# A change to a kernel

A Trainium2 kernel in Tile for eight cores. Each change is traced through the code before it is run; then its result is given, and at the end why.

## The inputs

From the reference program:

~~~python
kernel_name = 'mk_prb_d1_jaxref_r8_0d6f52'
_drawn_inputs = setup_float32
def setup_float32(seed: int=0):
    np.random.seed(seed)
    _w = jnp.asarray
    def _L0_attn_setup():
        import jax, jax.numpy as jnp
        import numpy as np
        DIM_IN, DIM_K, DIM_V, N_QUERY = (128, 128, 128, 8)
        def _kaiming_uniform(key, shape):
            fan_in = shape[-2] if len(shape) > 1 else shape[-1]
            gain = 1.0 / np.sqrt(3.0)
            bound = gain * np.sqrt(3.0 / fan_in)
            return jax.random.uniform(key, shape, jnp.float32, -bound, bound)
        key = jax.random.key(0)
        kx, kq, kk, kv, ko = jax.random.split(key, 5)
        x = jax.random.normal(kx, (4, 256, DIM_IN), dtype=jnp.float32)
        proj_q = _kaiming_uniform(kq, (N_QUERY, DIM_IN, DIM_K))
        proj_k = _kaiming_uniform(kk, (DIM_IN, DIM_K))
        proj_v = _kaiming_uniform(kv, (DIM_IN, DIM_V))
        proj_o = _kaiming_uniform(ko, (N_QUERY, DIM_IN, DIM_V))
        return {'x': x, 'proj_q': proj_q, 'proj_k': proj_k, 'proj_v': proj_v, 'proj_o': proj_o}
    _L0_attn_in = _L0_attn_setup()
    def _L0_ffn_setup():
        import jax, jax.numpy as jnp
        import numpy as np
        A, M, H = (4, 128, 128)
        E, N = (8, 512)
        key = jax.random.key(0)
        kx, k1, k2 = jax.random.split(key, 3)
        x = jax.random.normal(kx, (A, M, H), dtype=jnp.float32)
        w1 = jax.random.normal(k1, (E, H, N), dtype=jnp.float32) * 0.02
        w2 = jax.random.normal(k2, (E, N, H), dtype=jnp.float32) * 0.02
        return {'x': x, 'w1': w1, 'w2': w2}
    _L0_ffn_in = _L0_ffn_setup()
    _d = {'L0_attn_x': _L0_attn_in['x'], 'L0_attn_proj_q': _L0_attn_in['proj_q'], 'L0_attn_proj_k': _L0_attn_in['proj_k'], 'L0_attn_proj_v': _L0_attn_in['proj_v'], 'L0_attn_proj_o': _L0_attn_in['proj_o'], 'L0_ffn_w1': _L0_ffn_in['w1'], 'L0_ffn_w2': _L0_ffn_in['w2']}
    _x0 = _d['L0_attn_x']
    _d['L0_attn_x'] = jax.random.normal(jax.random.fold_in(jax.random.key(0), 1), (8, 1024, 128), dtype=_x0.dtype)
    del _x0
    return _d
def setup_float32(seed=0):
    import zlib
    import numpy as np
    out = dict(_drawn_inputs(seed))
    spreads = {}
    factors = {}
    for name, (base, spread) in spreads.items():
        noise = np.random.default_rng([zlib.crc32(name.encode()), seed]).standard_normal(out[name].shape)
        drawn = base * np.exp(spread * noise) if base else spread * noise
        out[name] = jnp.asarray(drawn.astype(out[name].dtype))
    for name, factor in factors.items():
        out[name] = (out[name] * factor).astype(out[name].dtype)
    return out
def setup_inputs():
    return {k: jnp.asarray(v).astype(jnp.bfloat16) for k, v in setup_float32(0).items()}
~~~

## The kernel

This version passes the check below.

~~~python
from contextlib import ExitStack
import concourse.bass as bass
from concourse import mybir
from concourse.libnrt import PhysicalAddress, get_dma_mask_from_physical, logical_to_physical_core_id
from concourse.masks import make_identity
BF = mybir.dt.bfloat16
F32 = mybir.dt.float32
ACT = mybir.ActivationFunctionType
ALU = mybir.AluOpType
ET = mybir.EngineType
CORES = ("core_a", "core_b", "hbm")
NH = 8
NB = 8
CB = 2
NC = 5
CQ = CB * 128
SHIFT = 65.0
LIMIT = 125.0 ** 2
AX = mybir.AxisListType.X
GROUP = [list(range(8))]
def input_shard_spec():
    return {
        "L0_attn_x": (CORES, None, None),
        "L0_ffn_w1": (CORES, None, None),
        "L0_ffn_w2": (CORES, None, None),
    }
def kernel(tc, ins, outs):
    nc = tc.nc
    x = ins["L0_attn_x"][0].rearrange("(p j) d -> p j d", j=NB)
    wq, wk = ins["L0_attn_proj_q"], ins["L0_attn_proj_k"]
    wv, wo = ins["L0_attn_proj_v"], ins["L0_attn_proj_o"]
    w1, w2 = ins["L0_ffn_w1"][0], ins["L0_ffn_w2"][0]
    out = outs[0][:, :, :].rearrange("r (p j) d -> p r (j d)", j=NB)
    x_last = ins["L0_attn_x"][0].rearrange("(h i j) d -> i h j d", h=2, j=NB)
    out_last = outs[0][:, :, :].rearrange("r (h i j) d -> i r h (j d)", h=2, j=NB)
    with ExitStack() as ctx:
        const = ctx.enter_context(tc.sbuf_pool(name="const", bufs=1))
        ptp = ctx.enter_context(tc.sbuf_pool(name="ptp", bufs=5))
        small = ctx.enter_context(tc.sbuf_pool(name="small", bufs=4))
        ring = ctx.enter_context(tc.psum_pool(name="ring", bufs=1))
        def ctile(shape, dt, name):
            return const.tile(shape, dt, name=name)
        xt = ctile([128, NB, 128], BF, "xt")
        xr = ctile([128, 2, 128], BF, "xr")
        xl = ctile([128, 2, 128], BF, "xl")
        wk_t = ctile([128, 128], BF, "wk_t")
        wv_t = ctile([128, 128], BF, "wv_t")
        wo_t = ctile([128, 4, 2, 128], BF, "wo_t")
        wq_t = ctile([128, NH, 128], BF, "wq_t")
        w1_t = ctile([128, 512], BF, "w1_t")
        w2_t = ctile([128, 4, 128], BF, "w2_t")
        wor = wo[:, :, :].rearrange("(a two) d v -> a (two d) v", two=2).rearrange("a (p e) v -> p a e v", e=2)
        wqr = wq[:, :, :].rearrange("h d k -> d h k")
        nc.sync.dma_start(out=xt[:, 0:4], in_=x[:, 0:4])
        nc.scalar.dma_start(out=wv_t[:], in_=wv[:, :])
        nc.sync.dma_start(out=wo_t[:], in_=wor)
        nc.scalar.dma_start(out=xt[:, 4:8], in_=x[:, 4:8])
        nc.scalar.preload_act_table_set("natural_log_exp_and_others")
        nc.sync.dma_start(out=wk_t[:], in_=wk[:, :])
        nc.sync.dma_start(out=wq_t[:, 0:4], in_=wqr[:, 0:4])
        nc.sync.dma_start(out=wq_t[:, 4:8], in_=wqr[:, 4:8])
        for e in range(2):
            nc.gpsimd.dma_start(out=xr[64 * e:64 * e + 64], in_=x_last[:, :, 6 + e])
        nc.sync.dma_start(out=w1_t[:], in_=w1[:, :])
        nc.sync.dma_start(out=w2_t[:], in_=w2[:, :].rearrange("(c n) h -> n c h", n=128))
        warm = ctile([128, 512], BF, "warm")
        nc.vector.memset(warm[:], 0.0)
        eps_t = ctile([128, 1], F32, "eps_t")
        nc.vector.memset(eps_t[:], 1e-5)
        ident = ctile([128, 128], BF, "ident")
        make_identity(nc, ident[:])
        va = ctile([128, NB, NH, 130], BF, "va")
        nc.gpsimd.memset(va[:, :, :, 128:129], 1.0)
        ones = ctile([128, 1], BF, "ones")
        nc.vector.memset(ones[:], 1.0)
        mean_w = ctile([128, 1], BF, "mean_w")
        nc.vector.memset(mean_w[:], 1.0 / 128)
        xn = ctile([128, NB, 128], BF, "xn")
        xnT = ctile([128, NB, 128], BF, "xnT")
        xnTf = xnT[:].rearrange("p j t -> p (j t)")
        kT = ctile([128, NB, 128], BF, "kT")
        qT = ctile([128, NH, 1024], BF, "qT")
        sq = ctile([128, NH, 1024], BF, "sq")
        sqk = ctile([128, 1024], BF, "sqk")
        safe = ctile([128, 5], F32, "safe")
        good = ctile([128, 1], mybir.dt.int32, "good")
        xbar = ctile([128, 1], BF, "xbar")
        nkbar = ctile([128, 1], F32, "nkbar")
        yacc = ctile([128, NB, 128], F32, "yacc")
        yout = ctile([128, NB, 128], BF, "yout")
        every = ctile([128, 3, 8, CQ], BF, "every")
        every_last = ctile([64, 2, 8, CQ], BF, "every_last")
        woT = ctile([128, 1152], BF, "woT")
        bw = ctile([128, NH, 128], BF, "bw")
        ge = ctile([128, 128], BF, "ge")
        gall = ctile([128, 8, 128], BF, "gall")
        g_t = ctile([128, 128], BF, "g_t")
        def slot(dt=F32):
            turn[0] += 1
            tag = f"slot{turn[0] % 3}"
            return ring.tile([128, 1024], dt, name=tag, tag=tag)
        def acc_slot(dt=F32):
            turn[1] += 1
            tag = f"acc{turn[1] % 2}"
            return ring.tile([128, 512 if dt == F32 else 1024], dt, name=tag, tag=tag)
        turn = [0, 0]
        def flat(ap):
            return ap.rearrange("p a b -> p (a b)")
        cc = ctx.enter_context(tc.collective(replica_groups=GROUP, shared_outs=[gall[:], every[:], every_last[:]], sems=1 + NC))
        ctx.enter_context(tc.manual_schedule(engines={ET.PE, ET.Activation, ET.DVE, ET.SP, ET.Pool}))
        st = ctile([128, NB, 6], F32, "st")
        mv = ctile([128, NB, 2], F32, "mv")
        lnv = ctile([128, NB], F32, "lnv")
        rstd = ctile([128, NB], F32, "rstd")
        def stats(js):
            for j in js:
                nc.vector.bn_stats(st[:, j], xt[:, j])
        def aggr(js):
            for j in js:
                nc.vector.bn_aggr(mv[:, j], st[:, j])
        def deviation(js):
            sl = slice(js[0], js[-1] + 1)
            nc.scalar.activation(lnv[:, sl], mv[:, sl, 1], ACT.Ln, bias=eps_t[:])
            nc.scalar.activation(rstd[:, sl], lnv[:, sl], ACT.Exp, scale=-0.5)
        def apply(js, eng=None):
            for j in js:
                (eng or nc.vector).tensor_scalar(xn[:, j], xt[:, j], mv[:, j, 0:1], rstd[:, j:j + 1],
                                                 ALU.subtract, ALU.mult)
        def transposes(u, js, first=False):
            if first:
                xps[u] = acc_slot(BF)
            for j in js:
                i = j - 4 * u
                nc.tensor.transpose(xps[u][:, i * 128:(i + 1) * 128], xn[:, j], ident[:])
        def evac_transposes(u):
            nc.vector.tensor_copy(xnTf[:, u * 512:(u + 1) * 512], xps[u][:, 0:512])
        xps = {}
        def evac_to(eng, dst, src):
            if eng == "a":
                nc.scalar.copy(dst, src)
            else:
                nc.vector.tensor_copy(dst, src)
        def wo_transposes(u):
            ps = acc_slot(BF)
            if u == 0:
                nc.tensor.transpose(ps[:, 0:128], wv_t[:], ident[:])
            for i in range(4):
                nc.tensor.transpose(ps[:, 128 + i * 128:256 + i * 128], wo_t[:, 2 * u + i // 2, i % 2], ident[:])
            if u == 0:
                nc.scalar.copy(woT[:, 0:640], ps[:, 0:640])
            else:
                nc.scalar.copy(woT[:, 640:1152], ps[:, 128:640])
        def bw_half(u, ps):
            rhs = woT[:, 128 + u * 512:640 + u * 512].rearrange("v (a e p) -> v a p e", a=2, e=2)
            nc.tensor.matmul(ps[:, 0:512], woT[:, 0:128], rhs, start=True, stop=True)
            evac_to("v" if u else "a", flat(bw[:, 4 * u:4 * u + 4]), ps[:, 0:512])
        ps = slot()
        for i in range(7):
            nc.tensor.matmul(ps[:, 0:512], warm[:, 0:128], warm[:], start=True, stop=True)
        stats([0, 1])
        aggr([0, 1])
        deviation([0, 1])
        stats([2, 3])
        aggr([2, 3])
        deviation([2, 3])
        wo_transposes(0)
        wo_transposes(1)
        apply([1], nc.gpsimd)
        apply([0])
        kps = slot()
        nc.tensor.matmul(kps[:, 0:1], xn[:, 0], mean_w[:], start=True, stop=True)
        stats([4])
        apply([2, 3])
        nc.vector.tensor_copy(xbar[:], kps[:, 0:1])
        transposes(0, [0, 2, 3, 1], True)
        nc.tensor.matmul(kps[:, 1:2], wk_t[:], xbar[:], start=True, stop=True)
        stats([5, 6, 7])
        evac_transposes(0)
        nc.vector.tensor_scalar(nkbar[:], kps[:, 1:2], -1.0, None, ALU.mult)
        bw_half(0, slot())
        aggr([4, 5, 6, 7])
        deviation([4, 5, 6, 7])
        D = 3
        items = []
        def keys(u, ps, eng):
            nc.tensor.matmul(ps, wk_t[:], xnTf[:, u * 512:(u + 1) * 512], start=True, stop=True)
            if eng == "a":
                nc.scalar.activation(flat(kT[:, 4 * u:4 * u + 4]), ps, ACT.Identity, bias=nkbar[:])
            else:
                nc.vector.tensor_scalar(flat(kT[:, 4 * u:4 * u + 4]), ps, nkbar[:], None, ALU.add)
        def square(eng, dst, src):
            eng.tensor_tensor(dst, src, src, ALU.mult)
        def q_item(c, u, eng, sq_eng=None):
            def fill(ps):
                for i in range(4):
                    nc.tensor.matmul(ps[:, i * CQ:(i + 1) * CQ], wq_t[:, 4 * u + i],
                                     xnTf[:, c * CQ:(c + 1) * CQ] if c < 3 else
                                     flat(xl[:]),
                                     start=True, stop=True)
            def evac(ps):
                q = qT[:, 4 * u:4 * u + 4, c * CQ:(c + 1) * CQ]
                evac_to(eng, q, ps[:].rearrange("p (h q) -> p h q", h=4))
                if sq_eng:
                    square(sq_eng, sq[:, 4 * u:4 * u + 4, c * CQ:(c + 1) * CQ], q)
            items.append((fill, evac, None))
        def v_item(g, t, eng):
            def fill(ps):
                for i in range(4):
                    nc.tensor.matmul(ps[:, i * 256:(i + 1) * 256], xnT[:, 4 * t + i], flat(bw[:, 2 * g:2 * g + 2]),
                                     start=True, stop=True)
            def evac(ps):
                evac_to(eng, va[:, 4 * t:4 * t + 4, 2 * g:2 * g + 2, 0:128],
                        ps[:].rearrange("p (j h d) -> p j h d", j=4, h=2))
            items.append((fill, evac, None))
        def run(item):
            ps = slot()
            item[0](ps)
            item[1](ps)
        nm = ctile([128, 6], BF, "nm")
        nmax = ctile([128, 6], F32, "nmax")
        def norms(ps, col, blocks, at=0, start=True):
            groups = blocks if isinstance(blocks[0], list) else [blocks]
            spans = []
            for g in groups:
                for i, b in enumerate(g):
                    nc.tensor.matmul(ps[:, at + i:at + i + 1], b, ones[:], start=start, stop=True,
                                     skip_group_check=not start)
                spans.append((at, at + len(g)))
                at += len(g)
            for i, (lo, hi) in enumerate(spans):
                nc.vector.reduce_max(nm[:, col + i:col + i + 1], ps[:, lo:hi], axis=AX)
        def decide(ps, cols, at=0, start=True):
            n = len(cols)
            for i, c in enumerate(cols):
                nc.tensor.matmul(ps[:, at + i * 128:at + 128 + i * 128], nm[:, c:c + 1].to_broadcast([128, 128]),
                                 ident[:], start=start, stop=True, skip_group_check=not start)
            nc.vector.reduce_max(nmax[:, cols[0]:cols[-1] + 1],
                                 ps[:, at:at + n * 128].rearrange("p (k t) -> p k t", k=n), axis=AX)
        def verdict(k, q, key):
            nc.vector.tensor_scalar(safe[:, k:k + 1], nmax[:, q:q + 1], nmax[:, key:key + 1], LIMIT, ALU.mult, ALU.is_le)
        def q_squares(h0, h1, c):
            return [sq[:, h, q * 128:(q + 1) * 128] for h in range(h0, h1) for q in range(c * CB, (c + 1) * CB)]
        def larger_squares(c):
            cols = slice(c * CQ, (c + 1) * CQ)
            nc.vector.tensor_tensor(sq[:, 0:4, cols], sq[:, 0:4, cols], sq[:, 4:8, cols], ALU.max)
            nc.vector.tensor_tensor(sq[:, 0:2, cols], sq[:, 0:2, cols], sq[:, 2:4, cols], ALU.max)
        SPARE = CB * 129
        hooks = {}
        def bound_hooks(k, blocks, at, then):
            def last(acc):
                decide(acc, [k + 1], SPARE + 64, False)
                verdict(k, k + 1, 0)
            hooks[at] = lambda acc: norms(acc, k + 1, blocks, SPARE, False)
            hooks[then] = last
        accs = {}
        def blocks_of(c):
            return [2 * c, 2 * c + 1] if c < 3 else [c + 3]
        def s_item(h, c, s, pieces=1):
            state = {}
            blocks = blocks_of(c)
            w = 128 * len(blocks)
            kbs = range(s * 4, s * 4 + 4) if c < 3 else range(NB)
            def fill(ps):
                for i, kb in enumerate(kbs):
                    nc.tensor.matmul(ps[:, i * w:(i + 1) * w], kT[:, kb], qT[:, h, blocks[0] * 128:blocks[0] * 128 + w],
                                     start=True, stop=True)
            def evac(ps):
                state["pt"] = pt = ptp.tile([128, 1024], BF, name="pt", tag="pt")
                k = 4 if c > 1 else 3 if c else 2 if h >= 4 else s
                n = 1024 // pieces
                for i in range(pieces):
                    nc.scalar.activation(pt[:, i * n:(i + 1) * n], ps[:, i * n:(i + 1) * n], ACT.Exp, bias=-SHIFT,
                                         scale=1.0 if c > 2 or (c == 2 and h > D - 2) else safe[:, k:k + 1])
            def post():
                pt = state["pt"]
                if kbs[0] == 0:
                    accs[h, c] = slot() if (h, c) == (NH - 1, NC - 1) else acc_slot()
                acc = accs[h, c]
                for i, kb in enumerate(kbs):
                    for qb in range(len(blocks)):
                        nc.tensor.matmul(acc[:, qb * 129:(qb + 1) * 129], pt[:, i * w + qb * 128:i * w + (qb + 1) * 128],
                                         va[:, kb, h, 0:129], start=(kb == 0 and qb == 0),
                                         stop=(kb == NB - 1 and qb == len(blocks) - 1), skip_group_check=True)
                if (h, c, s) in hooks:
                    hooks[h, c, s](acc)
                if kbs[-1] == NB - 1:
                    finish(h, c)
            items.append((fill, evac, post))
        def ffn_fill(ps):
            for j in range(NB):
                nc.tensor.matmul(ps[:, j * 128:(j + 1) * 128], xnT[:, j] if j < 6 else xl[:, j - 6], g_t[:],
                                 start=True, stop=True)
        def ffn_item():
            def evac(ps):
                nc.vector.tensor_tensor(flat(yacc[:, 0:CB]), ps[:, 0:CQ], flat(yacc[:, 0:CB]), ALU.add)
                nc.vector.tensor_tensor(flat(yacc[:, CB:6]), ps[:, CQ:768], flat(xt[:, CB:6]), ALU.add)
                nc.vector.tensor_tensor(flat(yacc[:, 6:8]), ps[:, 768:1024], flat(xr[:]), ALU.add)
            items.append((ffn_fill, evac, None))
        def slow_path():
            kept = list(turn)
            turn[0] += 1
            turn[1] += 1
            ps = slot()
            ffn_fill(ps)
            nc.vector.tensor_tensor(flat(yacc[:, 0:6]), ps[:, 0:768], flat(xt[:, 0:6]), ALU.add)
            nc.vector.tensor_tensor(flat(yacc[:, 6:8]), ps[:, 768:1024], flat(xr[:]), ALU.add)
            m = ctile([128, 1], F32, "slow_m")
            r = ctile([128, 1], F32, "slow_r")
            pb = ctile([128, NB, 128], BF, "slow_p")
            pT = ctile([128, NB, 128], BF, "slow_pT")
            vh = ctile([128, NB, 130], BF, "slow_v")
            qh = ctile([128, 1024], BF, "slow_q")
            qb = ctile([128, 128], BF, "slow_qb")
            with tc.For_i(0, NH) as h:
                nc.vector.tensor_copy(vh[:, :, 0:129], va[:, :, bass.ds(h, 1), 0:129].rearrange("p k o d -> p k (o d)"))
                nc.vector.tensor_copy(qh[:], qT[:, bass.ds(h, 1), :].rearrange("p o q -> p (o q)"))
                with tc.For_i(0, NB) as b:
                    nc.vector.tensor_copy(qb[:], qh[:, bass.ds(b * 128, 128)])
                    turn[0] = kept[0] + 1
                    ps = slot()
                    for u in range(2):
                        nc.tensor.matmul(ps[:, u * 512:(u + 1) * 512], qb[:], flat(kT[:, 4 * u:4 * u + 4]),
                                         start=True, stop=True)
                    nc.vector.reduce_max(m[:], ps[:], axis=AX, negate=True)
                    nc.scalar.activation(flat(pb[:]), ps[:], ACT.Exp, bias=m[:])
                    pp = slot(BF)
                    for kb in range(NB):
                        nc.tensor.transpose(pp[:, kb * 128:(kb + 1) * 128], pb[:, kb], ident[:])
                    nc.vector.tensor_copy(flat(pT[:]), pp[:])
                    acc = acc_slot()
                    for kb in range(NB):
                        nc.tensor.matmul(acc[:, 0:129], pT[:, kb], vh[:, kb, 0:129],
                                         start=(kb == 0), stop=(kb == NB - 1))
                    nc.vector.reciprocal(r[:], acc[:, 128:129])
                    y = yacc[:, bass.ds(b, 1)].rearrange("p o d -> p (o d)")
                    nc.vector.scalar_tensor_tensor(y, acc[:, 0:128], r[:], y, ALU.mult, ALU.add)
            nc.vector.tensor_copy(yout[:, 0:2 * CB], yacc[:, 0:2 * CB])
            turn[:] = kept
            nc.gpsimd.memset(kT[:], 0.0)
            nc.gpsimd.memset(va[:, :, :, 0:128], 0.0)
        def finish(h, c):
            acc = accs.pop((h, c))
            blocks = blocks_of(c)
            n = len(blocks)
            rl = small.tile([128, CB], F32, name="rl", tag="rl")
            a = acc[:, 0:n * 129].rearrange("p (j d) -> p j d", j=n)
            nc.vector.reciprocal(rl[:, 0:n], a[:, :, 128])
            for i, b in enumerate(blocks):
                prev = xt[:, b] if c == 0 and h == 0 else yacc[:, b]
                nc.vector.scalar_tensor_tensor(yout[:, b] if h == NH - 1 else yacc[:, b],
                                               a[:, i, 0:128], rl[:, i:i + 1], prev, ALU.mult, ALU.add)
            if h == NH - 1 and c > 1:
                gather(c)
        def ffn_weights(ps):
            w1T = ctile([128, 4, 128], BF, "w1T")
            for c in range(4):
                nc.tensor.transpose(ps[:, c * 128:(c + 1) * 128], w1_t[:, c * 128:(c + 1) * 128], ident[:])
            nc.vector.tensor_copy(flat(w1T[:]), ps[:, 0:512])
            def second():
                ps = slot()
                for c in range(4):
                    nc.tensor.matmul(ps[:, 0:128], w1T[:, c], w2_t[:, c], start=(c == 0), stop=(c == 3))
                nc.vector.tensor_copy(ge[:], ps[:, 0:128])
                inc = cc.remote_dma_broadcast_einops(gall[:], ge[:], remote_sem=cc.sems[0], repeat="R p f -> S p R f")
                cc.wait_inc(cc.sems[0], inc, acquire=[gall[:]])
            def third():
                gs = ctile([128, 4, 128], F32, "gs")
                nc.gpsimd.tensor_tensor(gs[:], gall[:, 0:4], gall[:, 4:8], ALU.add)
                nc.gpsimd.tensor_tensor(gs[:, 0:2], gs[:, 0:2], gs[:, 2:4], ALU.add)
                nc.gpsimd.tensor_tensor(g_t[:], gs[:, 0], gs[:, 1], ALU.add)
            second.third = third
            return second
        def gather(c):
            cols = slice(c * CQ, (c + 1) * CQ)
            if c < 3:
                own = [(flat(yout[:, c * CB:(c + 1) * CB]), out[:, 0, cols], lambda r: every[:, c, r])]
                got, rest = every[:, c], out[:, 1:8, cols]
            else:
                last = slice(6 * 128, 8 * 128)
                got, rest = every_last[:, c - 3], out_last[:, 1:8, c - 3, last]
                own = []
                for e in range(2):
                    at = slice((6 + e) * 128, (7 + e) * 128)
                    own.append((yout[64 * e:64 * e + 64, c + 3], out_last[:, 0, c - 3, at],
                                lambda r, e=e: every_last[:, c - 3, r, e * 128:(e + 1) * 128]))
            for mine, place, _ in own:
                nc.sync.dma_start(out=place, in_=mine)
            for arm in tc.SwitchCoreId([ET.Pool, ET.SP], n=256):
                rank = arm.logical % 8
                phys = [logical_to_physical_core_id(arm.logical - rank + r, arm.node_id_4) for r in range(8)]
                root = [p for p in range(128) if physical(p, arm.node_id_4) == arm.logical - rank][0]
                masks = {}
                for r in range(1, 8):
                    p = [p for p in range(128) if physical(p, arm.node_id_4) == arm.logical - rank + r][0]
                    masks[r] = get_dma_mask_from_physical(p, root)
                if rank == 0:
                    total = sum(bin(m).count("1") for m in masks.values()) * len(own)
                    cc.wait_inc(cc.sems[1 + c], total, acquire=[got])
                    nc.sync.dma_start(out=rest, in_=got[:, 1:8])
                else:
                    pa = PhysicalAddress.from_phys(root, node_id=arm.node_id_4)
                    for mine, _, place in own:
                        cc.remote_dma(place(rank), mine, remote_sem=cc.sems[1 + c],
                                      pid=pa.pnc, routing_id=pa.rid, dma_engine_mask=masks[rank])
        def physical(p, node):
            from concourse.libnrt import physical_to_logical_core_id
            return physical_to_logical_core_id(p, node)
        def held(item):
            item()
            fill, evac, post = items.pop()
            ps = slot()
            fill(ps)
            return lambda: evac(ps), post
        keys(0, acc_slot()[:], "v")
        square(nc.gpsimd, sqk[:, 0:512], flat(kT[:, 0:4]))
        first_q, _ = held(lambda: q_item(0, 0, "a"))
        first_q()
        apply([4, 5, 6, 7])
        first_v, _ = held(lambda: v_item(0, 0, "a"))
        second_v, _ = held(lambda: v_item(1, 0, "a"))
        transposes(1, [4, 5, 6, 7], True)
        square(nc.vector, sq[:, 0:4, 0:CQ], qT[:, 0:4, 0:CQ])
        evac_transposes(1)
        first_v()
        second_v()
        s00, p00 = held(lambda: s_item(0, 0, 0))
        bps = acc_slot()
        norms(bps, 1, [[sqk[:, i * 128:(i + 1) * 128] for i in range(4)], q_squares(0, 4, 0)])
        keys(1, acc_slot()[:], "a")
        decide(bps, [1, 2], 128)
        verdict(0, 2, 1)
        third_v, _ = held(lambda: v_item(0, 1, "v"))
        s00()
        square(nc.gpsimd, sqk[:, 512:1024], flat(kT[:, 4:8]))
        s10, p10 = held(lambda: s_item(1, 0, 0))
        third_v()
        turn[1] += 1
        second = ffn_weights(acc_slot(BF))
        s10()
        s20, p20 = held(lambda: s_item(2, 0, 0))
        s20()
        turn[1] += 1
        norms(bps, 0, [sqk[:, 512 + i * 128:640 + i * 128] for i in range(4)], 64)
        p00()
        decide(bps, [0], 384)
        nc.vector.tensor_tensor(nmax[:, 0:1], nmax[:, 0:1], nmax[:, 1:2], ALU.max)
        verdict(1, 2, 0)
        s01, p01 = held(lambda: s_item(0, 0, 1))
        s01()
        p10()
        s11, p11 = held(lambda: s_item(1, 0, 1))
        s11()
        q4, _ = held(lambda: q_item(0, 1, "v", nc.gpsimd))
        q4()
        p01()
        v3, _ = held(lambda: v_item(1, 1, "a"))
        v3()
        p11()
        s21, p21 = held(lambda: s_item(2, 0, 1))
        s21()
        p20()
        items.append((None, None, p21))
        bound_hooks(2, q_squares(4, 8, 0), (2, 0, 1), (3, 0, 0))
        q_item(1, 0, "v", nc.gpsimd)
        s_item(3, 0, 0)
        v_item(2, 0, "a")
        s_item(3, 0, 1)
        v_item(2, 1, "v")
        long_from = len(items)
        s_item(4, 0, 0)
        q_item(1, 1, "v", nc.gpsimd)
        s_item(4, 0, 1)
        v_item(3, 0, "a")
        s_item(5, 0, 0)
        v_item(3, 1, "v")
        s_item(5, 0, 1)
        s_item(6, 0, 0)
        ffn_item()
        s_item(6, 0, 1)
        s_item(7, 0, 0)
        s_item(7, 0, 1)
        hooks[4, 0, 1] = lambda acc: larger_squares(1)
        bound_hooks(3, q_squares(0, 2, 1), (5, 0, 1), (6, 0, 0))
        nc.gpsimd.tensor_copy(xl[:].rearrange("p h (e i) -> p h e i", e=2),
                              xnT[:, 6:8].rearrange("p e (h i) -> p h e i", h=2))
        for h in range(NH):
            s_item(h, 1, 0)
            if h < 4:
                q_item(2 + h // 2, h % 2, "va"[h % 2], nc.gpsimd)
            s_item(h, 1, 1)
        bound_hooks(4, q_squares(0, 2, 2) + q_squares(0, 2, 3), (5, 1, 0), (6, 1, 0))
        hooks[3, 1, 0] = lambda acc: larger_squares(2)
        hooks[4, 1, 0] = lambda acc: larger_squares(3)
        more = hooks[6, 1, 0]
        def last_decision(acc):
            more(acc)
            nc.vector.tensor_reduce(safe[:, 4:5], safe[:], axis=AX, op=ALU.min)
            nc.vector.tensor_copy(good[:], safe[:, 4:5])
        hooks[6, 1, 0] = last_decision
        check_at = len(items) - 1 + D
        for h in range(NH):
            s_item(h, 2, 0)
            s_item(h, 2, 1)
        long_to = len(items)
        for c in (3, 4):
            for h in range(NH):
                s_item(h, c, 0, 2 if c == 4 and h == NH - 1 else 1)
        n = len(items)
        posted = 0
        for i in range(n + 2):
            if i < n and items[i][0]:
                fill, evac, _ = items[i]
                ps = slot()
                fill(ps)
                evac(ps)
            lag = 2 if i < long_from or i >= long_to else D
            while posted <= i - lag:
                if items[posted][2]:
                    items[posted][2]()
                posted += 1
            if i == check_at:
                ok = nc.values_load(good[0:1, 0:1], min_val=0, max_val=1)
                with tc.If(ok == 0, preferred_fallthrough_block=False):
                    slow_path()
                gather(0)
                gather(1)
            if i == 0:
                bw_half(1, slot())
            if i == 1:
                second()
            if i == 5:
                second.third()
~~~

## The check

Each version is built for the chip and then run in the instruction-level simulator with its race detector on. The run must end, and the outputs must be finite and agree with the reference within bounds. A version can fail by a data race, a semaphore race, a deadlock, NaN or inf, wrong values, a read of memory that it has not written, or a refusal by the build. The simulator fills memory that was never written with NaN and refuses most reads of bytes that still belong to an earlier tile. Tile gives a tile its slot at its first write; tiles of one tag take their slots in the order in which the code first writes them, while other ready work may be reordered; a deadlock over slots is found when the kernel is built. The race detector takes semaphore waits and drains, with what follows from them, as order. Queue order serves between TensorE's matmuls and transposes, except in the row-tile case below; on another engine it does not order a compute instruction's write after an earlier compute instruction's read, whatever the distance. It also counts as data races, when nothing orders them, two engines on one PSUM bank and 32-partition quadrant, reads included; two matmuls from different row tiles of one tiling mode into one bank and quadrant; and two Pool instructions in which different Q7 cores both read or both write the same 16 partitions, the cores being counted from each operand's start partition. A wait on an engine's compute instruction covers its earlier compute instructions. Most reads of SBUF or PSUM bytes last written under another tensor's name are refused, padding included.

## Change 1, to the kernel above

~~~diff
--- before.py
+++ after.py
@@ -82,7 +82,7 @@
         qT = ctile([128, NH, 1024], BF, "qT")
         sq = ctile([128, NH, 1024], BF, "sq")
         sqk = ctile([128, 1024], BF, "sqk")
-        safe = ctile([128, 5], F32, "safe")
+        safe = ctile([128, 6], F32, "safe")
         good = ctile([128, 1], mybir.dt.int32, "good")
         xbar = ctile([128, 1], BF, "xbar")
         nkbar = ctile([128, 1], F32, "nkbar")
@@ -216,8 +216,8 @@
             ps = slot()
             item[0](ps)
             item[1](ps)
-        nm = ctile([128, 6], BF, "nm")
-        nmax = ctile([128, 6], F32, "nmax")
+        nm = ctile([128, 7], BF, "nm")
+        nmax = ctile([128, 7], F32, "nmax")
         def norms(ps, col, blocks, at=0, start=True):
             groups = blocks if isinstance(blocks[0], list) else [blocks]
             spans = []
@@ -248,9 +248,9 @@
         hooks = {}
         def bound_hooks(k, blocks, at, then):
             def last(acc):
-                decide(acc, [k + 1], SPARE + 64, False)
-                verdict(k, k + 1, 0)
-            hooks[at] = lambda acc: norms(acc, k + 1, blocks, SPARE, False)
+                decide(acc, [k + 2], SPARE + 64, False)
+                verdict(k, k + 2, 1)
+            hooks[at] = lambda acc: norms(acc, k + 2, blocks, SPARE, False)
             hooks[then] = last
         accs = {}
         def blocks_of(c):
@@ -266,7 +266,7 @@
                                      start=True, stop=True)
             def evac(ps):
                 state["pt"] = pt = ptp.tile([128, 1024], BF, name="pt", tag="pt")
-                k = 4 if c > 1 else 3 if c else 2 if h >= 4 else s
+                k = 4 if c > 1 else 3 if c else 2 if h >= 4 else 5 if h < 2 and s == 0 else s
                 n = 1024 // pieces
                 for i in range(pieces):
                     nc.scalar.activation(pt[:, i * n:(i + 1) * n], ps[:, i * n:(i + 1) * n], ACT.Exp, bias=-SHIFT,
@@ -411,43 +411,58 @@
             ps = slot()
             fill(ps)
             return lambda: evac(ps), post
-        keys(0, acc_slot()[:], "v")
-        square(nc.gpsimd, sqk[:, 0:512], flat(kT[:, 0:4]))
-        first_q, _ = held(lambda: q_item(0, 0, "a"))
-        first_q()
-        apply([4, 5, 6, 7])
+        kp = acc_slot()
+        nc.tensor.matmul(kp[:], wk_t[:], xnTf[:, 0:512], start=True, stop=True)
+        for i in range(2):
+            half = flat(kT[:, 2 * i:2 * i + 2])
+            nc.vector.tensor_scalar(half, kp[:, i * 256:(i + 1) * 256], nkbar[:], None, ALU.add)
+            square(nc.gpsimd, sqk[:, i * 256:(i + 1) * 256], half)
+        q_item(0, 0, "a")
+        first_q = items.pop()[0]
+        ps = slot()
+        first_q(ps)
+        for i in range(2):
+            nc.scalar.copy(qT[:, 2 * i:2 * i + 2, 0:CQ], ps[:, i * 512:(i + 1) * 512].rearrange("p (h q) -> p h q", h=2))
+        apply([4, 5])
+        square(nc.vector, sq[:, 0:2, 0:CQ], qT[:, 0:2, 0:CQ])
+        square(nc.gpsimd, sq[:, 2:4, 0:CQ], qT[:, 2:4, 0:CQ])
+        apply([6, 7])
         first_v, _ = held(lambda: v_item(0, 0, "a"))
         second_v, _ = held(lambda: v_item(1, 0, "a"))
-        transposes(1, [4, 5, 6, 7], True)
-        square(nc.vector, sq[:, 0:4, 0:CQ], qT[:, 0:4, 0:CQ])
-        evac_transposes(1)
+        transposes(1, [4, 5], True)
         first_v()
         second_v()
         s00, p00 = held(lambda: s_item(0, 0, 0))
         bps = acc_slot()
-        norms(bps, 1, [[sqk[:, i * 128:(i + 1) * 128] for i in range(4)], q_squares(0, 4, 0)])
-        keys(1, acc_slot()[:], "a")
-        decide(bps, [1, 2], 128)
-        verdict(0, 2, 1)
+        norms(bps, 2, [[sqk[:, i * 128:(i + 1) * 128] for i in range(4)], q_squares(0, 2, 0)])
+        transposes(1, [6, 7])
+        evac_transposes(1)
+        decide(bps, [2, 3], 128)
+        verdict(5, 3, 2)
+        s00()
+        norms(bps, 0, q_squares(2, 4, 0), 16)
+        keys(1, acc_slot()[:], "v")
+        square(nc.gpsimd, sqk[:, 512:1024], flat(kT[:, 4:8]))
         third_v, _ = held(lambda: v_item(0, 1, "v"))
-        s00()
-        square(nc.gpsimd, sqk[:, 512:1024], flat(kT[:, 4:8]))
+        decide(bps, [0], 384)
+        verdict(0, 0, 2)
+        third_v()
         s10, p10 = held(lambda: s_item(1, 0, 0))
-        third_v()
         turn[1] += 1
         second = ffn_weights(acc_slot(BF))
         s10()
         s20, p20 = held(lambda: s_item(2, 0, 0))
         s20()
         turn[1] += 1
-        norms(bps, 0, [sqk[:, 512 + i * 128:640 + i * 128] for i in range(4)], 64)
         p00()
-        decide(bps, [0], 384)
-        nc.vector.tensor_tensor(nmax[:, 0:1], nmax[:, 0:1], nmax[:, 1:2], ALU.max)
-        verdict(1, 2, 0)
+        norms(accs[0, 0], 1, [sqk[:, 512 + i * 128:640 + i * 128] for i in range(4)], SPARE, False)
+        p10()
+        decide(accs[0, 0], [1], SPARE + 64, False)
+        nc.vector.tensor_tensor(nmax[:, 1:2], nmax[:, 1:2], nmax[:, 2:3], ALU.max)
+        nc.vector.tensor_tensor(nmax[:, 0:1], nmax[:, 0:1], nmax[:, 3:4], ALU.max)
+        verdict(1, 0, 1)
         s01, p01 = held(lambda: s_item(0, 0, 1))
         s01()
-        p10()
         s11, p11 = held(lambda: s_item(1, 0, 1))
         s11()
         q4, _ = held(lambda: q_item(0, 1, "v", nc.gpsimd))
~~~

### Trace

**1. Hunks in order, no judgement.**
- `safe` grows from 5 to 6 columns.
- `nm` and `nmax` grow from 6 to 7 columns.
- `bound_hooks` moves its column from k+1 to k+2, and its key column from 0 to 1.
- `s_item` picks scale column 5 for c=0, h<2, s=0.
- The prologue splits the first keys, the first q evacuation, the squares, `apply` and `transposes(1, ...)` into halves. It computes three bounds in `bps`, puts the second-half key bound into `accs[0, 0]`, moves `keys(1)` to DVE, and moves `p10()` before `s01`. Tags touched are acc0, acc1 and slot0 to slot2.

**2. Sizes and columns.** Is any index out of range or never written?
- `bound_hooks` for k=2,3,4 uses nm/nmax columns 4,5,6 of 7.
- The prologue writes nm 2,3 through `norms(bps, 2, [...])`, nm 0 through `norms(bps, 0, ...)`, and nm 1 through `norms(accs[0, 0], 1, ...)`. Each is reduced into the same nmax column by `decide`.
- `safe` gets column 5 from `verdict(5, 3, 2)`, 0 from `verdict(0, 0, 2)`, 1 from `verdict(1, 0, 1)`, and 2,3,4 from the hooks. `tensor_reduce(safe[:, 4:5], safe[:], ...)` therefore reads six written columns. The three tiles grow by 4, 2 and 4 bytes, so no space sum is needed.

**3. Do the bounds cover what they scale?**
- nmax2 is the max over keys 0..511, nmax3 over heads 0,1 (2×2 = 4 blocks), and nmax0 over heads 2,3.
- `s_item(0,0,0)` and `s_item(1,0,0)` take k=5, which is nmax3·nmax2. `s_item(2,0,0)` and `s_item(3,0,0)` take k=s=0, which is nmax0·nmax2.
- For s=1, `verdict(1, 0, 1)` runs after nmax1 = max(1,2) and nmax0 = max(0,3). It covers all keys and heads 0..3. `verdict(0, 0, 2)` reads nmax0 before that overwrite in program order, and Tile tracks the WAR.
- The later hooks use nmax1, now the bound over all keys; the old code used column 0 for the same thing. Each verdict multiplies maxima over subsets of what the old verdicts covered, so a verdict of 1 stays 1. Values agree.

**4. acc tags by number.** `wo_transposes` takes 1 and 2, and `xps[0]` takes 3 (acc1).
- `kp` is 4 (acc0); `xps[1]` is 5 (acc1), from `first=True` on `[4, 5]` only.
- `bps` is 6 (acc0); `keys(1, ...)` is 7 (acc1). The `turn[1] += 1` skips 8.
- `ffn_weights` is 9 (acc1), 10 is skipped, p00 is 11 (acc1), p10 is 12 (acc0).

Does a first write come while the earlier tile is still needed? bps (acc0) follows the two DVE reads of `kp`. keys(1) (acc1) follows `evac_transposes(1)`. p10 takes acc0 from bps, whose last use is `decide(bps, [0], 384)`, placed before it. p01 later continues in acc1 as `accs[0, 0]`, which `finish(0,0)` has not popped. p20 is 13 (acc1), after p01. No tile is touched after its successor's first write.

**5. slot tags.** warm 1, kps 2, bw_half 3, first_q 4 (slot1), first_v 5 (slot2), second_v 6 (slot0), s00 7 (slot1), third_v 8 (slot2), s10 9 (slot0), s20 10 (slot1), s01 11 (slot2). s00 waits for the two ACT copies, third_v for `first_v()`, s10 for `second_v()`, s20 for the s00 exp, s01 for the third_v evacuation. All are issued earlier in the text.

**6. Can the fixed queues form a cycle?**
- PE: kp, q fill, two v fills, transposes 4,5, s00 fill, eight norm matmuls, transposes 6,7, decide, norms at 16, keys(1), third_v fill, decide at 384, s10 fill, w1 transposes.
- DVE: two key adds, apply 4,5, square of heads 0,1, apply 6,7, two reductions, evacuation, nmax reduction, verdict 5, nm0 reduction, key add, nmax0, verdict 0, third_v, w1T.
- ACT: q copies, two v copies, s00 exp, s10 exp.
- Pool: two sqk halves, square of heads 2,3, the second sqk half.

The tight spot is transposes 6,7 behind the norms. DVE's two reductions need only the norms, and its evacuation then needs transposes that PE issues without needing the evacuation. Decide waits for nm, already reduced. The s00 exp waits for verdict 5, which needs nothing from ACT beyond the q copies. Every wait points to an earlier program position, so no cycle exists.

**7. Written bits in bps.** norms columns 0..7, decide 128..383, norms 16..19, decide 384..511, all with `start=True`. The Trainium skill's page "PSUM — Partial Sum Buffer" states that `first_mm` clears bits over the bank and not data. Each of these results is a single matmul, so clearing a neighbour's bits loses no sum. 384+128 = 512 just fits.

**8. Written bits in accs[0, 0].** Does `start=False` at columns 258..261 and 322..449 add to stale data? p00's first matmul has kb=0, qb=0, so `start` is true and clears the whole bank. p00 then sets bits only in columns 0..257. The same PSUM page says a matmul without `first_mm` overwrites where the bit is clear, so both extra regions are overwritten. p01 starts at kb=4 with `start` false and adds onto columns 0..257, whose bits stay set. The partial attention sums survive.

**9. Same-bank conflicts.** DVE reads `bps` between PE writes: `norms(bps, 0, ..., 16)` comes after the nmax reduction of the same tile. Tile's bank tracker serializes two engines in one tensor, so the pair is ordered. The same holds for the reduction in `accs[0, 0]` before its decide. p10 writes another bank meanwhile. The `kp` halves are read by DVE alone, and the q halves by ACT alone.

**10. Operand legality and shapes.**
- The q copy goes from ps[512] viewed as [128, 2, 256] to `qT[:, 2*i:2*i+2, 0:CQ]`, which matches.
- `half` is 256 wide and matches its `sqk` slice.
- Pool's new squares read and write SBUF only, on all 128 partitions, so each Q7 core keeps its own 16.
- `first_q` is now item[0], the fill, and is called with `ps`, which is correct.

**11. Moved reads.** p10 reads `va` blocks 0..3 for head 1, written by `first_v()` (g=0), and its column of ones from the early memset. The norms of sqk 512.. follow Pool's square, which follows the DVE key add. ptp has five buffers: s00, s10, s20, s01, s11. The sixth, s21, follows p00. All writers precede their reads.

**12. Weighing.** Nothing traced ends in a fault. The riskiest access is the second-half key bound written into the live accumulator `accs[0, 0]`. It is closed by `start=(kb == 0 and qb == 0)`, with 258 as the first free column and 449 as the last used. The forecast is that the version passes.

Verdict before the run: it passes the check (chance of passing: 91 in 100).

### Result

The version passed the check.

## Why change 1 passed

A near version deadlocked:

~~~text
concourse.bass_interp.DeadlockException: Deadlock detected!
Tile acc0_345 (needed by I-346, InstMatmult from kernel.py::281) is waiting for a slot of tag 'acc0' (without tag= or offset=, a tile's tag is its name) of pool 'ring' (bufs=1); all of that tag's slots are held by acc0_272.
If the tiles on a line above must be live at the same time, raise bufs= for their tag or give some of them another tag.
Core 0, ins I-347, InstMatmult from kernel.py::281 deadlocked waiting for instruction I-346, InstMatmult from kernel.py::281 to start in instruction I-347
[cut]
~~~

From that version to this one:

~~~diff
--- before.py
+++ after.py
@@ -456,7 +456,7 @@
         turn[1] += 1
         p00()
-        norms(bps, 1, [sqk[:, 512 + i * 128:640 + i * 128] for i in range(4)], 64)
+        norms(accs[0, 0], 1, [sqk[:, 512 + i * 128:640 + i * 128] for i in range(4)], SPARE, False)
         p10()
-        decide(bps, [1], 128)
+        decide(accs[0, 0], [1], SPARE + 64, False)
         nc.vector.tensor_tensor(nmax[:, 1:2], nmax[:, 1:2], nmax[:, 2:3], ALU.max)
         nc.vector.tensor_tensor(nmax[:, 0:1], nmax[:, 0:1], nmax[:, 3:4], ALU.max)
~~~

The version holds because `bps` is finished with before `p10()`. Counting `turn[1]`, `kp` is 4 (acc0), `xps[1]` 5 (acc1), `bps` 6 (acc0), `keys(1, ...)` 7 (acc1), `ffn_weights` 9 (acc1), p00 11 (acc1) and p10 12 (acc0). With `bufs=1`, p10's first matmul takes the slot of `bps` and must wait until every access to `bps` is done. Here the last is `decide(bps, [0], 384)` with its reduction, far above `p10()`. The late key bound goes to `accs[0, 0]`, p00's tile in acc1, which lives on until p01.

The near version kept `norms(bps, 1, ..., 64)` before `p10()` and `decide(bps, [1], 128)` after it. The decide matmul then stands behind p10's matmuls on TensorE, while p10 waits for acc0 to be released after that decide. The message names the tag: `acc0_345` waits and `acc0_272` holds it. By the hunk headers, `kernel.py::281` is the matmul in `post`, so these are p10's accumulator and `bps`, the tile before it in acc0. The rule is the settled one for Tile: a tile takes its slot at its first write, in code order.

The borrowed columns are safe as well. p00's first `start` clears the bank's bits and p00 writes only columns 0..257, so 258..261 and 322..449 are overwritten, by the PSUM page.

The trace in hindsight. Step 4 decided it: it numbered p10 as 12 (acc0) and saw that `decide(bps, [0], 384)`, the last use of `bps`, is "placed before it". That is the slot hazard on which the near version deadlocked. Step 8 closes the other real risk, the written bits of the live accumulator, with columns that recount correctly. Step 12 ranks that access as the riskiest, and the slot order it also depended on had been closed by then. The pass settles, for the simulator, the queue order of step 6 and the bank order of step 9. On a chip this is not run.

To carry over. When work on a PSUM tile of a one-buffer tag is moved past another tile's first write, number the tiles of that tag and check that the older tile's last access still precedes the newer tile's first write. When results are parked in a live accumulator instead, check that its opening `start` cleared their columns' bits and that nothing has written them since.
